# A change to a kernel

A Trainium2 kernel in raw Bass. Each change is traced through the code before it is run; then its result is given, and at the end why.

## The inputs

From the reference program:

~~~python
kernel_name = 'mk_sandwich_d1_jaxref_r4_36eee2'
~~~

The reference program's inputs, by name, type and shape:

~~~text
L0_attn_x: float32 [4, 1024, 512]
L0_attn_w_qkv: float32 [1536, 512]
L0_attn_b_qkv: float32 [1536]
L0_attn_w_out: float32 [512, 512]
L0_attn_b_out: float32 [512]
L0_ffn_gate_w: float32 [512, 1536]
L0_ffn_up_w: float32 [512, 1536]
L0_ffn_down_w: float32 [1536, 512]
L0_ffn_gate_scale: float32 [1536]
L0_ffn_up_scale: float32 [1536]
L0_ffn_down_scale: float32 [512]
~~~

## The kernel

This version passes the check below. Parts that the changes do not touch are left out, as marked.

~~~python
from contextlib import ExitStack
import numpy as np
import concourse.bass as bass
from concourse import mybir
F32 = mybir.dt.float32
F16 = mybir.dt.float16
U32 = mybir.dt.uint32
ALU = mybir.AluOpType
ACT = mybir.ActivationFunctionType
AX = mybir.AxisListType
P = 128
D = 512
KT = D // P
I = 1536
IT = I // P
H = 16
DH = D // H
HG = P // DH
TOK = 256
T = TOK // P
EPS = 1e-5
P_SHIFT = 20
EXPONENT = 0x7F800000
E4M3_TINY = 2.0 ** -6
E4M3_MAGIC = 1.5 * 2.0 ** 20
E4M3_OVER = 3.4028e38 / 455.0
LEAD = 14
STATE_SHIFT = 17
def sandwich(nc, x, w_qkv_t, b_qk, b_v, w_out_t, b_out, gate_w, up_w, down_w, gate_s, up_s, down_s,
             mask_c, decay_q_c, decay_k_c, lam_c, eye_c, out):
    units = x.shape[0] // TOK
    per_seq = 1024 // TOK
    chunks = T * per_seq
    x_u = x.rearrange("(n t p) d -> n p t d", t=T, p=P)
    out_u = out.rearrange("(n t p) d -> n t p d", t=T, p=P)
    with ExitStack() as ctx:
        def sb(name, shape, dt=F32):
            return ctx.enter_context(nc.sbuf_tensor(name, shape, dt))
        def sem(name):
            return ctx.enter_context(nc.semaphore(name))
        dram_qk = nc.dram_tensor("dram_qk", [units, 2, 2, P, KT * TOK], F16, kind="Internal").ap()
        dram_kd = nc.dram_tensor("dram_kd", [units, 2, P, KT * TOK], F16, kind="Internal").ap()
        dram_v = nc.dram_tensor("dram_v", [units, T, P, 2 * D], F16, kind="Internal").ap()
        w_pool = sb("w_pool", [P, KT * 3 * D])
        w_halves = w_pool[:, :].bitcast(F16).rearrange("p (s k n) -> p s k n", s=2, k=KT)
        wqkv_hi, wqkv_lo = w_halves[:, 0], w_halves[:, 1]
        h_hl = w_pool[:, 0:3072].bitcast(F16).rearrange("p (s k t) -> p s k t", s=2, k=IT)
        sil = w_pool[:, 3072:3584].rearrange("p (j t) -> p j t", j=2)
        y2 = w_pool[:, 3584:4608].rearrange("p (t d) -> p t d", t=T)
        h32 = w_pool[:, 4608:5632].rearrange("p (i n) -> p i n", i=2)
        wout_hl = sb("wout_hl", [P, 2, KT, D], F16)
        gate_q = sb("gate_q", [P, KT, I], F16)
        up_q = sb("up_q", [P, KT, I], F16)
        down_q = sb("down_q", [P, IT, D], F16)
        mask = sb("mask", [P, H, P])
        decay_q = sb("decay_q", [P, H])
        decay_k = sb("decay_k", [P, KT, P])
        lam = sb("lam", [P, KT])
        bqk = sb("bqk", [P, 3 * KT])
        bv = sb("bv", [P, D])
        bo = sb("bo", [P, D])
        ds_t = sb("ds_t", [P, D])
        gs_t = sb("gs_t", [P, IT])
        us_t = sb("us_t", [P, IT])
        small = sb("small", [P, 64])
        row_max = sb("row_max", [P, 12])
        row_sum = sb("row_sum", [P, 4])
        eps_t = sb("eps_t", [P, 2, T])
        qk_hl = sb("qk_hl", [P, 2, 2 * KT, TOK], F16)
        q32 = sb("q32", [P, 2, 2, TOK])
        kd32 = sb("kd32", [P, KT, TOK])
        kd_hl = sb("kd_hl", [P, 2, KT, TOK], F16)
        v32 = sb("v32", [P, T, D])
        vv = sb("vv", [P, T, 2 * D], F16)
        att_pool = sb("att_pool", [P, KT * 3 * D])
        f_pool = sb("f_pool", [P, 8192])
        pr_hl = att_pool[:, 4096:KT * 3 * D].bitcast(F16).rearrange("p (s h c) -> p s h c", s=2, h=H)
        w_stage = att_pool[:, :].rearrange("p (k n) -> p k n", k=KT)
        stacks = [half.bitcast(F16).rearrange("p (s h t) -> p s h t", s=2, h=H)
                  for half in (att_pool[:, 0:4096], f_pool[:, 0:4096])]
        kt_0 = sb("kt_0", [P, T, 2, D], F16)
        vva_0 = sb("vva_0", [P, T, 2 * D], F16)
        kt = [kt_0[:, :], f_pool[:, 4096:5120].bitcast(F16).rearrange("p (t s d) -> p t s d", t=T, s=2)]
        vva = [vva_0[:, :], f_pool[:, 5120:6144].bitcast(F16).rearrange("p (t c) -> p t c", t=T)]
        x1_hl = f_pool[:, 6144:8192].bitcast(F16).rearrange("p (u s k t) -> p u s k t", u=2, s=2, k=KT)
        f_stage = [f_pool[:, n * I:(n + 1) * I] for n in range(3)]
        f_magic = [f_pool[:, n * I:(n + 1) * I] for n in (3, 4)]
        qn_pool = sb("qn_pool", [P, 2 * KT * TOK])
        qn = qn_pool[:, :].bitcast(F16).rearrange("p (u s k t) -> p u s k t", u=2, s=2, k=KT)
        wout_stage = qn_pool[:, :].rearrange("p (k d) -> p k d", k=KT)
        state = sb("state", [P, KT, DH])
        state_d = sb("state_d", [P, KT, DH])
        state_hl = sb("state_hl", [P, 2, KT, P], F16)
        eye = state[:, :, :].rearrange("p k d -> p (k d)")
        ones = state_d[:, :, :].rearrange("p k d -> p (k d)")
        warm = ones.bitcast(F16)
        x_first = f_magic[0][:, 0:KT * TOK].rearrange("p (k t) -> p k t", k=KT)
        p32 = sb("p32", [P, 2, D])
        o32 = sb("o32", [P, T, D])
        o_t = sb("o_t", [P, 2, KT, TOK], F16)
        o_scale = sb("o_scale", [P, 2, 5, T])
        xr = sb("xr", [P, 3, T, D])
        y32 = sb("y32", [P, T, D])
        hl_1 = sb("hl_1", [P, T, 2, D], F16)
        stats = sb("stats", [P, 4, T, 6])
        mv = sb("mv", [P, 4, T, 2])
        rstd = sb("rstd", [P, 4, 3, T])
        bank = [ctx.enter_context(nc.psum_tensor(f"bank{n}", [P, D], F32)) for n in range(6)]
        att = ctx.enter_context(nc.psum_tensor("att", [P, 2 * D], F32))
        b_gate, b_up = bank[0], bank[1]
        b_t = [bank[2][:, :], bank[3][:, :]]
        b_s = [bank[4], bank[5]]
        b_y = [att[:, 0:D], att[:, D:2 * D]]
        w_in = [sem(f"w_in{k}") for k in range(KT)]
        eye_in = sem("eye_in")
        bias_in, tab_in, scl_in, wout_in, decay_in = (
            sem("bias_in"), sem("tab_in"), sem("scl_in"), sem("wout_in"), sem("decay_in"))
        f_in = [sem(f"f_in{n}") for n in range(3)]
        chain = sem("chain")
        w_max, w_max_all = sem("w_max"), sem("w_max_all")
        w_hi_d, w_lo_d, w_scale_d = sem("w_hi_d"), sem("w_lo_d"), sem("w_scale_d")
        row_max_d, row_sum_d, row_sum_mm, root_d, norms_d = (
            sem("row_max_d"), sem("row_sum_d"), sem("row_sum_mm"), sem("root_d"), sem("norms_d"))
        f_magic_d, f_sum_d, f_q_d = sem("f_magic_d"), sem("f_sum_d"), sem("f_q_d")
        wout_max, wout_max_all, wout_scale_d = sem("wout_max"), sem("wout_max_all"), sem("wout_scale_d")
        wout_hi_d, wout_lo_d = sem("wout_hi_d"), sem("wout_lo_d")
        eps_d = sem("eps_d")
        x_in = [sem("x_in0"), sem("x_in1")]
        x_first_in, x_first_mm, x_first_d, bv_in = sem("x_first_in"), sem("x_first_mm"), sem("x_first_d"), sem("bv_in")
        stack_in = [sem("stack_in0"), sem("stack_in1")]
        kt_in = [sem("kt_in0"), sem("kt_in1")]
        v_in = [sem("v_in0"), sem("v_in1")]
        q_in = [sem("q_in0"), sem("q_in1")]
        xr_in = [sem(f"xr_in{n}") for n in range(3)]
        x_turned = [sem("x_turned0"), sem("x_turned1")]
        o_turned = [sem(f"o_turned{t}") for t in range(T)]
        x1_turned = sem("x1_turned")
        q_spilled, k_spilled, kd_spilled = sem("q_spilled"), sem("k_spilled"), sem("kd_spilled")
        v_spilled = [sem(f"v_spilled{t}") for t in range(T)]
        stored = [sem(f"stored{t}") for t in range(T)]
        qk_mm, v_mm, score_mm, carry_mm, state_mm, att_mm = (
            sem("qk_mm"), sem("v_mm"), sem("score_mm"), sem("carry_mm"), sem("state_mm"), sem("att_mm"))
        out_mm, gate_mm, up_mm, down_mm = sem("out_mm"), sem("gate_mm"), sem("up_mm"), sem("down_mm")
        x_hi_d, x_lo_d = sem("x_hi_d"), sem("x_lo_d")
        q_d, q_hi_d, q_lo_d = sem("q_d"), sem("q_hi_d"), sem("q_lo_d")
        k_hi_d, k_lo_d, kd_d, kd_hi_d, kd_lo_d = (
            sem("k_hi_d"), sem("k_lo_d"), sem("kd_d"), sem("kd_hi_d"), sem("kd_lo_d"))
        v_d, v_hi_d, v_lo_d = sem("v_d"), sem("v_hi_d"), sem("v_lo_d")
        p_d, p_hi_d, p_lo_d = sem("p_d"), sem("p_hi_d"), sem("p_lo_d")
        state_0, carry_d, state_dec, state_u, state_hi_d, state_lo_d = (
            sem("state_0"), sem("carry_d"), sem("state_dec"), sem("state_u"), sem("state_hi_d"), sem("state_lo_d"))
        o_half_d, o_d, o_max_d, o_exp_d, o_div_d, o_mul_d, o_hi_d, o_lo_d = (
            sem("o_half_d"), sem("o_d"), sem("o_max_d"), sem("o_exp_d"), sem("o_div_d"), sem("o_mul_d"),
            sem("o_hi_d"), sem("o_lo_d"))
        y_d, x1_d, x1_hi_d, x1_lo_d = sem("y_d"), sem("x1_d"), sem("x1_hi_d"), sem("x1_lo_d")
        centred_d, last_d = sem("centred_d"), sem("last_d")
        silu_d, h_d, h_hi_d, h_lo_d, y2_d, fin_d = (
            sem("silu_d"), sem("h_d"), sem("h_hi_d"), sem("h_lo_d"), sem("y2_d"), sem("fin_d"))
        bn_d = [sem(f"bn_d{n}") for n in range(4)]
        mv_d = [sem(f"mv_d{n}") for n in range(4)]
        ve_d = [sem(f"ve_d{n}") for n in range(4)]
        pow_d = [sem(f"pow_d{n}") for n in range(4)]
        rs_d = [sem(f"rs_d{n}") for n in range(4)]
        nrm_d = [sem(f"nrm_d{n}") for n in range(4)]
        N_TAB, N_SCL = 3, 3
        LN_X, LN_Y, LN_X1, LN_Y2 = range(4)
        def at_least(engine, done, count):
            if count > 0:
                engine.wait_ge(done, count)
        def piece_in(n):
            w, k = (gate_w, up_w, down_w)[n // 4], n % 4
            if n < 8:
                return w[k * P:(k + 1) * P, :]
            return w[3 * k * P:3 * (k + 1) * P, :].rearrange("(c p) n -> p c n", p=P)
        def stage_for(n):
            return f_stage[n % 3] if n < 8 else f_stage[n % 3].rearrange("p (c n) -> p c n", n=D)
        def piece_out(n):
            if n < 8:
                return (gate_q, up_q)[n // 4][:, n % 4]
            return down_q[:, 3 * (n % 4):3 * (n % 4) + 3].rearrange("p c n -> p (c n)")
        UNIT_STEPS = {6: ((0, 0),), 7: ((0, 1),), 8: ((0, 2),), 9: ((0, 3),),
                      11: ((1, 0),), 12: ((1, 1), (1, 2)), 13: ((1, 3),)}
        def x_src(n):
            return xr[:, n % 2]
        def x_half(n):
            if n % 2:
                return hl_1[:, :]
            return p32[:, :].rearrange("p t d -> p (t d)").bitcast(F16).rearrange("p (t s d) -> p t s d", t=T, s=2)
        x_odd = xr[:, 2].rearrange("p t d -> p (t d)").bitcast(F16).rearrange("p (s k t) -> p s k t", s=2, k=KT)
        def x_mov(n):
            return x_odd if n % 2 else o_t[:, :]
        def o_mov(u):
            return o_t[:, :] if u else x1_hl[:, 1]
        def x_landed(n):
            return x_turned[n % 2], 32 * (n // 2 + 1)
        def qk_bank(n, i):
            if n < LEAD:
                return (b_t + b_y)[i]
            return (b_gate, b_up)[i % 2][:, :]
        def v_bank(n, t):
            return b_s[t][:, :] if n < LEAD else (b_gate, b_up)[t][:, :]
        def att_out(part):
            return att[:, :].rearrange("p (h s d) -> p h s d", s=2, d=DH)[:, :, part]
        def heads(g):
            return slice(HG * g, HG * (g + 1))
        def by_head(half):
            return half.rearrange("p (h c) -> p h c", h=HG)
        def over_d(table):
            return table.unsqueeze(2).to_broadcast([P, H, DH])
        def over_e(table):
            return table.unsqueeze(2).to_broadcast([P, KT, DH])
        last_tile = out_u[units - 1, T - 1]
        def cols(h):
            return slice(h * D // 2, (h + 1) * D // 2)
        def third(w, part, half):
            return w[:, 2 * half:2 * half + 2, part * D:(part + 1) * D]
        def strip(j):
            return slice(DH * j, DH * (j + 1))
        def has_carry(s, c):
            return (T * s + c) % chunks != 0
        def has_state(s, c):
            return (T * s + c) % chunks != chunks - 1
        def carries(s, c):
            n = T * s + c
            return n - (n + chunks - 1) // chunks
        def states(s, c):
            n = T * s + c
            return n - n // chunks
        block = ctx.enter_context(nc.Block())
        @block.sync
        def _(sp):
            def load_x(n):
                at_least(sp, x_lo_d, 2 * (n - 1))
                if n == 2:
                    sp.wait_ge(x_first_mm, 2)
                sp.dma_start(x_src(n), x_u[n]).then_inc(x_in[n % 2], 16)
            def turned(half, t):
                return half[:, :, t * P:(t + 1) * P]
            def turn_x(n):
                for t in range(T):
                    sp.wait_ge(x_lo_d, 2 * n + t + 1)
                    if t == 0:
                        at_least(sp, v_mm, 2 * (n - 1))
                    sp.dma_start_transpose(turned(x_mov(n).rearrange("p s k t -> p (s k) t"), t),
                                           x_half(n)[:, t].rearrange("p s d -> p (s d)")
                                           ).then_inc(x_turned[n % 2], 16)
            def turn_o_tile(s, t):
                sp.wait_ge(o_lo_d, 2 * s + t + 1)
                if s and t == 0:
                    sp.wait_ge(out_mm, 2 * s)
                    sp.wait_ge(v_mm, 2 * (LEAD + 1))
                sp.dma_start_transpose(turned(o_mov(s).rearrange("p s k t -> p (s k) t"), t),
                                       hl_1[:, t].rearrange("p s d -> p (s d)")).then_inc(o_turned[t], 16)
            def turn_o(s):
                for t in range(T):
                    turn_o_tile(s, t)
            def turn_x1(u):
                for t in range(T):
                    sp.wait_ge(x1_lo_d, 2 * u + t + 1)
                    if t == 0:
                        at_least(sp, up_mm, 6 * (u - 1))
                    sp.dma_start_transpose(turned(x1_hl[:, u % 2].rearrange("p s k t -> p (s k) t"), t),
                                           hl_1[:, t].rearrange("p s d -> p (s d)")).then_inc(x1_turned, 16)
            def spill_q(n):
                sp.wait_ge(q_lo_d, 2 * n + 2)
                for part in range(2):
                    sp.dma_start(dram_qk[n, 0, part], qk_hl[:, part, 0:KT].rearrange("p k t -> p (k t)")
                                 ).then_inc(q_spilled, 16)
            def spill_k(n):
                sp.wait_ge(k_lo_d, 2 * n + 2)
                for part in range(2):
                    sp.dma_start(dram_qk[n, 1, part], qk_hl[:, part, KT:2 * KT].rearrange("p k t -> p (k t)")
                                 ).then_inc(k_spilled, 16)
            def spill_kd(n):
                sp.wait_ge(kd_lo_d, 2 * n + 2)
                for part in range(2):
                    sp.dma_start(dram_kd[n, part], kd_hl[:, part].rearrange("p k t -> p (k t)")
                                 ).then_inc(kd_spilled, 16)
            def spill_v(n):
                for t in range(T):
                    sp.wait_ge(v_lo_d, 2 * n + t + 1)
                    sp.dma_start(dram_v[n, t], vv[:, t]).then_inc(v_spilled[t], 16)
            def may_load(s):
                if s >= 2:
                    sp.wait_ge(score_mm, 8 * (s - 1))
                    sp.wait_ge(carry_mm, carries(s - 1, 0))
                    sp.wait_ge(state_mm, states(s - 1, 0))
                    sp.wait_ge(att_mm, 2 * (s - 1))
                else:
                    sp.wait_ge(wout_lo_d, 1)
                    sp.wait_ge(*((f_q_d, 12) if s else (w_lo_d, 6)))
            def load_stack(s, which, parts):
                sp.wait_ge(*((k_spilled if which else q_spilled), 32 * (s + 1)))
                for r in range(4):
                    sp.dma_start(stacks[s % 2][DH * r:DH * (r + 1), which].rearrange("d (j g) t -> d j (g t)", g=KT),
                                 dram_qk[s, which, parts[r]].rearrange("(j d) f -> d j f", d=DH)
                                 ).then_inc(stack_in[s % 2], 16)
            def load_q(s):
                for part in range(2):
                    sp.dma_start(qn[:, s % 2, part].rearrange("p k t -> p (k t)"), dram_qk[s, 0, part]
                                 ).then_inc(q_in[s % 2], 16)
            def load_v(s):
                for t in range(T):
                    sp.wait_ge(v_spilled[t], 16 * (s + 1))
                sp.dma_start(vva[s % 2], dram_v[s].rearrange("t p c -> p t c")).then_inc(v_in[s % 2], 16)
            def load_kt(s):
                sp.wait_ge(kd_spilled, 32 * (s + 1))
                sp.dma_start_transpose(kt[s % 2].rearrange("p t s d -> p t (s d)"),
                                       dram_kd[s].rearrange("s p (g t) -> (s p g) t", g=KT)).then_inc(kt_in[s % 2], 16)
            def load_unit(s, step=None):
                if step in (None, 0):
                    if s != 2:
                        may_load(s)
                    load_stack(s, 1, (0, 0, 1, 1))
                if step in (None, 1):
                    load_stack(s, 0, (0, 1, 0, 1))
                if step in (None, 2):
                    load_q(s)
                    load_v(s)
                if step in (None, 3):
                    load_kt(s)
            def load_xr(s):
                if s < 2:
                    sp.wait_ge(x_lo_d, 2 * units)
                elif s == 2:
                    sp.wait_ge(v_mm, 2 * units)
                else:
                    sp.wait_ge(fin_d, 2 * (s - 2))
                sp.dma_start(xr[:, s % 3], x_u[s]).then_inc(xr_in[s % 3], 16)
            def store(v, t):
                sp.wait_ge(fin_d, 2 * v + t + 1)
                sp.dma_start(out_u[v, t], y2[:, t]).then_inc(stored[t], 16)
            def load_piece(n):
                at_least(sp, f_q_d, n - 2)
                sp.dma_start(stage_for(n), piece_in(n)).then_inc(f_in[n % 3], 16)
            def ahead(k):
                if k + 3 < units:
                    load_x(k + 3)
                if k:
                    spill_v(k - 1)
                    if 3 <= k + 2 < 12:
                        load_piece(k + 2)
                spill_q(k)
                spill_k(k)
                if k + 2 < units:
                    turn_x(k + 2)
                spill_kd(k)
                if k == 0:
                    sp.dma_start(bo[:, :], b_out).then_inc(wout_in, 16)
                    for dst, src in ((mask[:, :, :], mask_c), (decay_q[:, :], decay_q_c), (lam[:, :], lam_c)):
                        sp.dma_start(dst, src).then_inc(tab_in, 16)
            for t, landed in enumerate((x_first_in, x_in[0])):
                sp.dma_start(x_src(0)[:, t], x_u[0, :, t]).then_inc(landed, 16)
            for k in range(KT):
                sp.dma_start(w_stage[:, k], w_qkv_t[k * P:(k + 1) * P, :]).then_inc(w_in[k], 16)
            load_x(1)
            turn_x(0)
            sp.dma_start(decay_k[:, :], decay_k_c).then_inc(decay_in, 16)
            load_piece(0)
            load_x(2)
            load_piece(1)
            turn_x(1)
            load_piece(2)
            sp.dma_start(wout_stage, w_out_t.rearrange("(k p) n -> p k n", p=P)).then_inc(wout_in, 16)
            for k in range(LEAD):
                ahead(k)
                if k in UNIT_STEPS:
                    for unit, step in UNIT_STEPS[k]:
                        load_unit(unit, step)
            load_xr(0)
            spill_v(LEAD - 1)
            spill_q(LEAD)
            sp.wait_ge(score_mm, 8)
            load_unit(2, 0)
            load_unit(2, 1)
            turn_o_tile(0, 0)
            spill_k(LEAD)
            sp.wait_ge(state_mm, 2)
            load_unit(2, 3)
            turn_o_tile(0, 1)
            spill_kd(LEAD)
            spill_v(LEAD)
            sp.wait_ge(carry_mm, 1)
            sp.wait_ge(att_mm, 2)
            load_unit(2, 2)
            load_xr(1)
            spill_q(LEAD + 1)
            spill_k(LEAD + 1)
            turn_x1(0)
            turn_o(1)
            for s in range(2, units + 2):
                u, v = s - 1, s - 2
                if s == 2:
                    spill_v(units - 1)
                    spill_kd(units - 1)
                if v >= 1:
                    store(v - 1, 0)
                if s + 1 < units:
                    load_unit(s + 1)
                if v >= 1:
                    store(v - 1, 1)
                if s < units:
                    load_xr(s)
                if u < units:
                    turn_x1(u)
                if s < units:
                    turn_o(s)
            store(units - 1, 0)
            sp.wait_ge(last_d, 2)
            sp.dma_start(last_tile[:, cols(1)], y2[:, 1, cols(1)]).then_inc(stored[1], 16)
            sp.wait_ge(stored[0], 16 * units)
            sp.wait_ge(stored[1], 16 * (units + 1))
        @block.scalar
        def _(act):
            def w_hi(dst, src):
                nc.scalar.activation(dst, src, ACT.Copy, scale=small[:, 11:12]).then_inc(w_hi_d, 1)
            def normalised(ln, dst, src, t):
                return nc.scalar.activation(dst, src, ACT.Identity, scale=rstd[:, ln, 0, t:t + 1],
                                            bias=rstd[:, ln, 1, t:t + 1])
            def x_normalise_tile(n, t):
                act.wait_ge(rs_d[LN_X], n + 2 if n else t + 1)
                normalised(LN_X, x_src(n)[:, t], x_src(n)[:, t], t).then_inc(nrm_d[LN_X], 1)
            def x_normalise(n):
                for t in range(T):
                    x_normalise_tile(n, t)
            def x_hi_tile(n, t):
                act.wait_ge(nrm_d[LN_X], 2 * n + t + 1)
                nc.scalar.copy(x_half(n)[:, t, 0], x_src(n)[:, t]).then_inc(x_hi_d, 1)
            def x_first_tile(t):
                act.wait_ge(x_first_mm, t + 1)
                nc.scalar.copy(x_first[:, :, t * P:(t + 1) * P],
                               b_s[t].rearrange("p (k c) -> p k c", k=KT)).then_inc(x_first_d, 1)
            def x_hi(n):
                if n >= 2:
                    act.wait_ge(*x_landed(n - 2))
                for t in range(T):
                    x_hi_tile(n, t)
            def q_hi(n, i):
                act.wait_ge(qk_mm, 4 * n + i + 1)
                at_least(act, q_lo_d, 2 * (n - 1) + i + 1)
                if n == 0:
                    act.wait_ge(w_lo_d, 1)
                for j in range(2):
                    o = 2 * i + j
                    ins = nc.scalar.activation(q32[:, i, j], qk_bank(n, i)[:, j * TOK:(j + 1) * TOK],
                                               ACT.Identity, bias=bqk[:, o:o + 1],
                                               scale=1.0 if n else small[:, 11:12])
                ins.then_inc(q_d, 1)
                at_least(act, q_spilled, 32 * n)
                act.wait_ge(q_d, 2 * n + i + 1)
                nc.scalar.copy(qk_hl[:, 0, 2 * i:2 * i + 2].rearrange("p k t -> p (k t)"),
                               q32[:, i].rearrange("p k t -> p (k t)")).then_inc(q_hi_d, 1)
            def k_hi(n, i):
                act.wait_ge(qk_mm, 4 * n + i + 1)
                at_least(act, k_spilled, 32 * n)
                for j in range(2):
                    o = 2 * i + j
                    ins = nc.scalar.activation(qk_hl[:, 0, o], qk_bank(n, i)[:, j * TOK:(j + 1) * TOK],
                                               ACT.Identity, bias=bqk[:, o:o + 1])
                ins.then_inc(k_hi_d, 1)
            def kd_hi_half(n, i):
                at_least(act, kd_spilled, 32 * n)
                act.wait_ge(kd_d, 2 * n + i + 1)
                nc.scalar.copy(kd_hl[:, 0, 2 * i:2 * i + 2].rearrange("p k t -> p (k t)"),
                               kd32[:, 2 * i:2 * i + 2].rearrange("p k t -> p (k t)")).then_inc(kd_hi_d, 1)
            def kd_hi(n):
                for i in range(2):
                    kd_hi_half(n, i)
            def v_hi_tile(n, t):
                act.wait_ge(v_d, 2 * n + t + 1)
                at_least(act, v_spilled[t], 16 * n)
                nc.scalar.copy(vv[:, t].rearrange("p (h s d) -> p h s d", h=H, s=2)[:, :, 0],
                               v32[:, t].rearrange("p (h d) -> p h d", h=H)).then_inc(v_hi_d, 1)
            def v_hi(n):
                for t in range(T):
                    v_hi_tile(n, t)
            def probs_hi(s, c, half):
                if c and half == 0:
                    act.wait_ge(att_mm, 2 * s + 1)
                for g in range(2 * half, 2 * half + 2):
                    act.wait_ge(p_d, 8 * s + 4 * c + g + 1)
                    nc.scalar.copy(pr_hl[:, 0, heads(g)], by_head(p32[:, g % 2])).then_inc(p_hi_d, 1)
            def state_hi(s, c):
                if not has_state(s, c):
                    return
                n = states(s, c)
                act.wait_ge(state_u, n + 1)
                if has_carry(s, c):
                    act.wait_ge(carry_mm, carries(s, c) + 1)
                if n == 0:
                    act.wait_ge(state_0, 1)
                for j in range(HG):
                    ins = nc.scalar.activation(state_hl[strip(j), 0, :, strip(j)], state[strip(j)], ACT.Copy,
                                               scale=2.0 ** -STATE_SHIFT)
                ins.then_inc(state_hi_d, 1)
            def o_hi_tile(s, c):
                act.wait_ge(o_mul_d, s + 2 if s else c + 1)
                if s:
                    act.wait_ge(x1_turned, 32 * s)
                else:
                    act.wait_ge(*x_landed(units - 1))
                nc.scalar.activation(hl_1[:, c, 0], o32[:, c], ACT.Copy, scale=o_scale[:, s % 2, 3, c:c + 1]
                                     ).then_inc(o_hi_d, 1)
            def o_hi(s):
                for c in range(T):
                    o_hi_tile(s, c)
            def y_normalise(u, t):
                act.wait_ge(rs_d[LN_Y], 2 * u + t + 1)
                normalised(LN_Y, y32[:, t], y32[:, t], t).then_inc(nrm_d[LN_Y], 1)
            def x1_hi(u, t):
                act.wait_ge(rs_d[LN_X1], 2 * u + t + 1)
                act.wait_ge(o_turned[t], 16 * (u + 1))
                normalised(LN_X1, y32[:, t], xr[:, u % 3, t], t).then_inc(nrm_d[LN_X1], 1)
                normalised(LN_X1, hl_1[:, t, 0], xr[:, u % 3, t], t).then_inc(x1_hi_d, 1)
            def y2_normalise(v, t):
                act.wait_ge(rs_d[LN_Y2], 2 * v + t + 1)
                normalised(LN_Y2, y2[:, t], y2[:, t], t).then_inc(nrm_d[LN_Y2], 1)
            def silu(v, i):
                act.wait_ge(gate_mm, 6 * v + i + 1)
                if i:
                    act.wait_ge(h_d, 6 * v + i)
                for j in range(2):
                    ins = nc.scalar.activation(sil[:, j], b_gate[:, j * TOK:(j + 1) * TOK], ACT.Silu,
                                               scale=gs_t[:, 2 * i + j:2 * i + j + 1])
                ins.then_inc(silu_d, 1)
            def h_hi(v, i):
                act.wait_ge(h_d, 6 * v + i + 1)
                nc.scalar.copy(h_hl[:, 0, 2 * i:2 * i + 2].rearrange("p k t -> p (k t)"),
                               h32[:, i % 2]).then_inc(h_hi_d, 1)
# ... lines 530 to 654 left out
        def _(pe):
            def sum_rows():
                pe.wait_ge(eps_d, 3)
                pe.wait_ge(row_sum_d, 1)
                nc.tensor.matmul(b_gate[:, 0:4], ones, row_sum[:, :], start=True, stop=True).then_inc(row_sum_mm, 1)
            def spread(out, col):
                return nc.tensor.matmul(out, small[:, col:col + 1].to_broadcast([P, P]), eye, start=True, stop=True)
            def spread_w_max():
                pe.wait_ge(w_max, 1)
                spread(b_gate[:, 0:P], 5).then_inc(w_max_all, 1)
            def spread_wout_max():
                pe.wait_ge(wout_max, 1)
                for n in range(3):
                    ins = spread(b_up[:, n * P:(n + 1) * P], 20 + n)
                ins.then_inc(wout_max_all, 1)
            def constant_products(count):
                for n in range(count):
                    nc.tensor.matmul(b_up[:, 0:2 * P], warm[:, 0:P], warm, start=True, stop=True)
            def turn_first(t):
                pe.wait_ge(nrm_d[LN_X], t + 1)
                for k in range(KT):
                    ins = nc.tensor.transpose(b_s[t][:, k * P:(k + 1) * P], x_src(0)[:, t, k * P:(k + 1) * P], eye)
                ins.then_inc(x_first_mm, 1)
            def project_first(o):
                for k in range(KT):
                    ins = nc.tensor.matmul(qk_bank(0, o // 2)[:, o % 2 * TOK:(o % 2 + 1) * TOK],
                                           w_stage[:, k, o * P:(o + 1) * P], x_first[:, k], start=(k == 0),
                                           stop=(k == KT - 1))
                if o % 2:
                    ins.then_inc(qk_mm, 1)
# ... lines 685 to 722 left out
            def scores(s, c, half):
                if c == 0 and half == 0:
                    pe.wait_ge(stack_in[s % 2], 128 * (s // 2 + 1))
                    if s == 0:
                        pe.wait_ge(v_d, 2 * LEAD)
                for g in range(2 * half, 2 * half + 2):
                    at_least(pe, p_d, 8 * s + 4 * c + g - 1)
                    for j in range(HG):
                        ins = nc.tensor.matmul(b_s[g % 2][:, j * P:(j + 1) * P],
                                               stacks[s % 2][:, 1, KT * j + g, c * P:(c + 1) * P],
                                               stacks[s % 2][:, 0, KT * j + g, c * P:(c + 1) * P], start=True, stop=True)
                    ins.then_inc(score_mm, 1)
# ... lines 735 to 776 left out
            def project(u, t):
                pe.wait_ge(o_turned[t], 16 * (u + 1))
                if t == 0:
                    if u == 0:
                        pe.wait_ge(wout_lo_d, 1)
                    pe.wait_ge(o_d, 2 * u + 2)
                for k in range(KT):
                    for n, (a, b) in enumerate(((0, 0), (0, 1), (1, 0))):
                        ins = nc.tensor.matmul(b_y[t], o_mov(u)[:, a, k, t * P:(t + 1) * P], wout_hl[:, b, k],
                                               start=(k == 0 and n == 0), stop=(k == KT - 1 and n == 2))
                ins.then_inc(out_mm, 1)
# ... lines 788 to 828 left out
            def down_by_halves(v):
                pe.wait_ge(h_d, 6 * v + 6)
                for h, b in enumerate((b_up, b_gate)):
                    if h:
                        pe.wait_ge(y2_d, 2 * v + 1)
                    for k in range(IT):
                        for part in range(2):
                            ins = nc.tensor.matmul(b[:, cols(h)], h_hl[:, part, k, P:TOK], down_q[:, k, cols(h)],
                                                   start=(k == 0 and part == 0), stop=(k == IT - 1 and part == 1))
                    ins.then_inc(down_mm, 1)
            def ahead(k):
                if k == 3:
                    spread_wout_max()
                if k:
                    project_qk(k, 0)
                    project_qk(k, 1)
                project_qk(k, 2)
                project_qk(k, 3)
                if k == 12:
                    sum_rows()
                project_v(k, 0)
                project_v(k, 1)
# ... lines 851 to 939 left out
            def inverse_std(ln, val, cols):
                nc.gpsimd.tensor_tensor(rstd[:, ln, 2, cols], mv[:, ln, cols, 1], eps_t[:, 0, cols],
                                        ALU.add).then_inc(ve_d[ln], 1)
                pool.wait_ge(ve_d[ln], val)
                nc.gpsimd.tensor_tensor(rstd[:, ln, 0, cols], rstd[:, ln, 2, cols], eps_t[:, 1, cols],
                                        ALU.pow).then_inc(pow_d[ln], 1)
                pool.wait_ge(pow_d[ln], val)
                for t in range(T)[cols]:
                    ins = nc.gpsimd.tensor_scalar(rstd[:, ln, 1, t:t + 1], mv[:, ln, t, 0:1], -1.0,
                                                  rstd[:, ln, 0, t:t + 1], ALU.mult, ALU.mult)
                ins.then_inc(rs_d[ln], 1)
            def inverse_std_x(n):
                pool.wait_ge(mv_d[LN_X], 2 * n + 2)
                at_least(pool, nrm_d[LN_X], 2 * n)
                inverse_std(LN_X, n + 2, slice(0, T))
            def inverse_std_first(t):
                pool.wait_ge(mv_d[LN_X], t + 1)
                inverse_std(LN_X, t + 1, slice(t, t + 1))
            def inverse_std_of(ln, u, t):
                pool.wait_ge(mv_d[ln], 2 * u + t + 1)
                at_least(pool, x1_hi_d if ln == LN_X1 else nrm_d[ln], 2 * (u - 1) + t + 1)
                inverse_std(ln, 2 * u + t + 1, slice(t, t + 1))
            def x_lo(n):
                for t in range(T):
                    pool.wait_ge(x_hi_d, 2 * n + t + 1)
                    nc.gpsimd.tensor_tensor(x_half(n)[:, t, 1], x_src(n)[:, t], x_half(n)[:, t, 0], ALU.subtract
                                            ).then_inc(x_lo_d, 1)
            def q_lo(n, i):
                pool.wait_ge(q_hi_d, 2 * n + i + 1)
                nc.gpsimd.tensor_tensor(qk_hl[:, 1, 2 * i:2 * i + 2].rearrange("p k t -> p (k t)"),
                                        q32[:, i].rearrange("p k t -> p (k t)"),
                                        qk_hl[:, 0, 2 * i:2 * i + 2].rearrange("p k t -> p (k t)"),
                                        ALU.subtract).then_inc(q_lo_d, 1)
            def kd_lo_half(n, i):
                pool.wait_ge(kd_hi_d, 2 * n + i + 1)
                nc.gpsimd.tensor_tensor(kd_hl[:, 1, 2 * i:2 * i + 2].rearrange("p k t -> p (k t)"),
                                        kd32[:, 2 * i:2 * i + 2].rearrange("p k t -> p (k t)"),
                                        kd_hl[:, 0, 2 * i:2 * i + 2].rearrange("p k t -> p (k t)"),
                                        ALU.subtract).then_inc(kd_lo_d, 1)
            def kd_lo(n):
                for i in range(2):
                    kd_lo_half(n, i)
            def v_lo(n):
                for t in range(T):
                    pool.wait_ge(v_hi_d, 2 * n + t + 1)
                    halves = vv[:, t].rearrange("p (h s d) -> p h s d", h=H, s=2)
                    nc.gpsimd.tensor_tensor(halves[:, :, 1], v32[:, t].rearrange("p (h d) -> p h d", h=H),
                                            halves[:, :, 0], ALU.subtract).then_inc(v_lo_d, 1)
            def state_decay(s, c):
                if not has_state(s, c):
                    return
                at_least(pool, state_u, states(s, c))
                if has_carry(s, c):
                    nc.gpsimd.tensor_tensor(state_d[:, :], state[:, :], over_e(lam[:, :]), ALU.mult
                                            ).then_inc(state_dec, 1)
                else:
                    nc.gpsimd.memset(state_d[:, :], 0.0).then_inc(state_dec, 1)
            def probs_lo_block(s, c, g):
                pool.wait_ge(p_hi_d, 8 * s + 4 * c + g + 1)
                nc.gpsimd.tensor_tensor(pr_hl[:, 1, heads(g)], by_head(p32[:, g % 2]),
                                        pr_hl[:, 0, heads(g)], ALU.subtract).then_inc(p_lo_d, 1)
            def probs_lo(s, c, half):
                for g in range(2 * half, 2 * half + 2):
                    probs_lo_block(s, c, g)
            def residual(u, t):
                pool.wait_ge(nrm_d[LN_Y], 2 * u + t + 1)
                pool.wait_ge(xr_in[u % 3], 16 * (u // 3 + 1))
                nc.gpsimd.tensor_tensor(xr[:, u % 3, t], xr[:, u % 3, t], y32[:, t], ALU.add).then_inc(x1_d, 1)
            def x1_lo(u, t):
                pool.wait_ge(x1_hi_d, 2 * u + t + 1)
                nc.gpsimd.tensor_tensor(hl_1[:, t, 1], y32[:, t], hl_1[:, t, 0], ALU.subtract).then_inc(x1_lo_d, 1)
            def h_lo(v, i):
                pool.wait_ge(h_hi_d, 6 * v + i + 1)
                nc.gpsimd.tensor_tensor(h_hl[:, 1, 2 * i:2 * i + 2].rearrange("p k t -> p (k t)"), h32[:, i % 2],
                                        h_hl[:, 0, 2 * i:2 * i + 2].rearrange("p k t -> p (k t)"),
                                        ALU.subtract).then_inc(h_lo_d, 1)
            def last_root(val):
                nc.gpsimd.tensor_tensor(rstd[:, LN_Y2, 2, 1:2], mv[:, LN_Y2, 1:2, 1], eps_t[:, 0, 1:2],
                                        ALU.add).then_inc(ve_d[LN_Y2], 1)
                pool.wait_ge(ve_d[LN_Y2], val)
                nc.gpsimd.tensor_tensor(rstd[:, LN_Y2, 0, 1:2], rstd[:, LN_Y2, 2, 1:2], eps_t[:, 1, 1:2],
                                        ALU.pow).then_inc(pow_d[LN_Y2], 1)
            def final(v, t):
                pool.wait_ge(nrm_d[LN_Y2], 2 * v + t + 1)
                nc.gpsimd.tensor_tensor(y2[:, t], xr[:, v % 3, t], y2[:, t], ALU.add).then_inc(fin_d, 1)
# ... lines 1025 to 1133 left out
        def _(dve):
            links = [0]
            def link(ins):
                links[0] += 1
                ins.then_inc(chain, 1)
                dve.wait_ge(chain, links[0])
            def col(a, n=1):
                return small[:, a:a + n]
            def power_of_two(dst, src, low, high):
                link(nc.vector.tensor_scalar(dst.bitcast(U32), src.bitcast(U32), EXPONENT, None, ALU.bitwise_and))
                link(nc.vector.tensor_scalar(dst, dst, low, high, ALU.max, ALU.min))
# ... lines 1145 to 1171 left out
            def w_lo(n, lo, hi, src):
                dve.wait_ge(w_hi_d, n + 1)
                nc.vector.scalar_tensor_tensor(out=lo, in0=src, scalar=col(11), in1=hi, op0=ALU.mult,
                                               op1=ALU.subtract).then_inc(w_lo_d, 1)
            def magic(n):
                dve.wait_ge(f_in[n % 3], 16 * (n // 3 + 1))
                at_least(dve, f_q_d, n - 1)
                if n == 0:
                    dve.wait_ge(qk_mm, 2)
                buf = f_magic[n % 2]
                link(nc.vector.tensor_scalar(buf.bitcast(U32), f_stage[n % 3].bitcast(U32), EXPONENT, None,
                                             ALU.bitwise_and))
                nc.vector.tensor_scalar(buf, buf, E4M3_TINY, E4M3_MAGIC, ALU.max, ALU.mult).then_inc(f_magic_d, 1)
            def rounded_sum(n):
                dve.wait_ge(f_magic_d, n + 1)
                nc.vector.tensor_tensor(f_stage[n % 3], f_stage[n % 3], f_magic[n % 2], ALU.add).then_inc(f_sum_d, 1)
            def rounded(n):
                dve.wait_ge(f_sum_d, n + 1)
                nc.vector.tensor_tensor(piece_out(n), f_stage[n % 3], f_magic[n % 2], ALU.subtract
                                        ).then_inc(f_q_d, 1)
            def limits():
                dve.wait_ge(wout_in, 32)
                dve.wait_ge(scl_in, 16 * N_SCL)
                nc.vector.tensor_reduce(col(21), gs_t[:, :], AX.X, ALU.max, apply_absolute_value=True)
                nc.vector.tensor_reduce(col(22), us_t[:, :], AX.X, ALU.max, apply_absolute_value=True)
                nc.vector.tensor_reduce(col(20), wout_stage.rearrange("p k n -> p (k n)"), AX.X, ALU.max,
                                        apply_absolute_value=True).then_inc(wout_max, 1)
            def scale_wout():
                dve.wait_ge(wout_max_all, 1)
                link(nc.vector.tensor_reduce(col(36, 3), b_up[:, 0:3 * P].rearrange("p (n q) -> p n q", n=3), AX.X,
                                             ALU.max))
                power_of_two(col(16), col(36), 2.0 ** -60, 2.0 ** 100)
                link(nc.vector.tensor_scalar(col(17), col(16), 2.0 ** -13, None, ALU.mult))
                nc.vector.tensor_tensor(col(13), col(13), col(17), ALU.mult)
                nc.vector.reciprocal(col(18), col(17)).then_inc(wout_scale_d, 1)
                dve.wait_ge(wout_scale_d, 1)
            def split_wout():
                dve.wait_ge(wout_hi_d, 1)
                nc.vector.scalar_tensor_tensor(out=wout_hl[:, 1], in0=wout_stage, scalar=col(18),
                                               in1=wout_hl[:, 0], op0=ALU.mult, op1=ALU.subtract
                                               ).then_inc(wout_lo_d, 1)
            def row_limit(n):
                dve.wait_ge(f_q_d, n + 1)
                ins = nc.vector.tensor_reduce(row_max[:, n:n + 1], piece_out(n), AX.X, ALU.max,
                                              apply_absolute_value=True)
                ins.then_inc(row_max_d, 1)
            def row_sums():
                dve.wait_ge(row_max_d, 12)
                link(nc.vector.tensor_reduce(col(24), row_max[:, :], AX.X, ALU.max))
                link(nc.vector.tensor_scalar(col(25), col(24), E4M3_OVER, 0.0, ALU.mult, ALU.mult))
                link(nc.vector.tensor_tensor(row_max[:, 0:8], row_max[:, 0:8], row_max[:, 0:8], ALU.mult))
                link(nc.vector.tensor_reduce(row_sum[:, 0:2], row_max[:, 0:8].rearrange("p (w k) -> p w k", w=2), AX.X,
                                             ALU.add))
                nc.vector.tensor_scalar(row_sum[:, 2:4], row_sum[:, 0:2], 0.0, col(25), ALU.mult, ALU.add
                                        ).then_inc(row_sum_d, 1)
            def norms():
                dve.wait_ge(row_sum_mm, 1)
                nc.vector.tensor_scalar(col(26, 4), b_gate[:, 0:4], 1.0, None, ALU.mult).then_inc(norms_d, 1)
                dve.wait_ge(norms_d, 1)
                link(nc.vector.tensor_scalar(col(24), col(26), 2.0 ** -60, None, ALU.add))
                nc.vector.tensor_scalar(col(50), col(27), 2.0 ** -60, col(24), ALU.add, ALU.mult).then_inc(norms_d, 1)
            def scale_h():
                dve.wait_ge(root_d, 1)
                link(nc.vector.reciprocal(col(52), col(51)))
                link(nc.vector.tensor_tensor(col(53), col(37), col(38), ALU.mult))
                link(nc.vector.scalar_tensor_tensor(out=col(54), in0=col(52), scalar=float(D), in1=col(53),
                                                    op0=ALU.mult, op1=ALU.mult))
                power_of_two(col(55), col(54), 2.0 ** -60, 2.0 ** 100)
                link(nc.vector.tensor_scalar(col(56), col(55), 2.0 ** -14, None, ALU.mult))
                link(nc.vector.reciprocal(col(57), col(56)))
                nc.vector.tensor_scalar(us_t[:, :], us_t[:, :], col(57), None, ALU.mult)
                link(nc.vector.tensor_scalar(ds_t[:, :], ds_t[:, :], col(56), col(28), ALU.mult, ALU.add))
            def moments(ln, val, src, t):
                nc.vector.bn_stats(stats[:, ln, t], src).then_inc(bn_d[ln], 1)
                dve.wait_ge(bn_d[ln], val)
                if ln == LN_X:
                    at_least(dve, rs_d[ln], (val - 1) // 2 + 1 if val > T else 0)
                else:
                    at_least(dve, rs_d[ln], val - T)
                nc.vector.bn_aggr(mv[:, ln, t], stats[:, ln, t]).then_inc(mv_d[ln], 1)
            def moments_x(n):
                dve.wait_ge(x_in[n % 2], 16 * (n // 2 + 1))
                for t in range(T):
                    moments(LN_X, 2 * n + t + 1, x_src(n)[:, t], t)
# ... lines 1256 to 1276 left out
            def v_sum(n, t):
                dve.wait_ge(v_mm, 2 * n + t + 1)
                at_least(dve, v_lo_d, 2 * (n - 1) + t + 1)
                nc.vector.tensor_tensor(v32[:, t], v_bank(n, t), bv[:, :], ALU.add).then_inc(v_d, 1)
            def masked(s, c, half):
                for g in range(2 * half, 2 * half + 2):
                    dve.wait_ge(score_mm, 8 * s + 4 * c + g + 1)
                    at_least(dve, p_lo_d, 8 * s + 4 * c + g - 1)
                    nc.vector.tensor_tensor(by_head(p32[:, g % 2]), by_head(b_s[g % 2][:, :]),
                                            mask[:, heads(g)], ALU.mult).then_inc(p_d, 1)
            def o_heads(c):
                return o32[:, c].rearrange("p (h d) -> p h d", d=DH)
# ... lines 1289 to 1305 left out
            def state_lo(s, c):
                if not has_state(s, c):
                    return
                dve.wait_ge(state_hi_d, states(s, c) + 1)
                for j in range(HG):
                    r = strip(j)
                    ins = nc.vector.scalar_tensor_tensor(out=state_hl[r, 1, :, r], in0=state[r],
                                                         scalar=2.0 ** -STATE_SHIFT, in1=state_hl[r, 0, :, r],
                                                         op0=ALU.mult, op1=ALU.subtract)
                ins.then_inc(state_lo_d, 1)
            def out_sum(s, c):
                n = 2 * s + c + 1
                dve.wait_ge(att_mm, n)
                if has_carry(s, c):
                    dve.wait_ge(carry_d, carries(s, c) + 1)
                    ins = nc.vector.tensor_tensor(o_heads(c), att_out(0), o_heads(c), ALU.add)
                else:
                    at_least(dve, o_lo_d, 2 * s)
                    ins = nc.vector.tensor_scalar(o_heads(c), att_out(0), 1.0, None, ALU.mult)
                ins.then_inc(o_half_d, 1)
                dve.wait_ge(o_half_d, n)
                nc.vector.tensor_tensor(o_heads(c), att_out(1), o_heads(c), ALU.add).then_inc(o_d, 1)
            def o_max(s, c):
                dve.wait_ge(o_d, 2 * s + c + 1)
                nc.vector.tensor_reduce(o_scale[:, s % 2, 0, c:c + 1], o32[:, c], AX.X, ALU.max,
                                        apply_absolute_value=True).then_inc(o_max_d, 1)
            def scale_o(s, tiles, val):
                sc = o_scale[:, s % 2, :, tiles]
                dve.wait_ge(o_max_d, 2 * s + tiles.stop)
                nc.vector.tensor_scalar(sc[:, 1].bitcast(U32), sc[:, 0].bitcast(U32), EXPONENT, None,
                                        ALU.bitwise_and).then_inc(o_exp_d, 1)
                dve.wait_ge(o_exp_d, val)
                nc.vector.tensor_scalar(sc[:, 2], sc[:, 1], 2.0 ** -60, 2.0 ** -14, ALU.max, ALU.mult
                                        ).then_inc(o_div_d, 1)
                dve.wait_ge(o_div_d, val)
                nc.vector.tensor_scalar(sc[:, 4], sc[:, 2], col(13), None, ALU.mult)
                nc.vector.reciprocal(sc[:, 3], sc[:, 2]).then_inc(o_mul_d, 1)
            def o_lo_tile(s, c):
                dve.wait_ge(o_hi_d, 2 * s + c + 1)
                nc.vector.scalar_tensor_tensor(out=hl_1[:, c, 1], in0=o32[:, c],
                                               scalar=o_scale[:, s % 2, 3, c:c + 1], in1=hl_1[:, c, 0],
                                               op0=ALU.mult, op1=ALU.subtract).then_inc(o_lo_d, 1)
            def o_lo(s):
                for c in range(T):
                    o_lo_tile(s, c)
            def y_moments(u, t):
                dve.wait_ge(out_mm, 2 * u + t + 1)
                at_least(dve, x1_lo_d, 2 * (u - 1) + t + 1)
                nc.vector.scalar_tensor_tensor(out=y32[:, t], in0=b_y[t], scalar=o_scale[:, u % 2, 4, t:t + 1],
                                               in1=bo[:, :], op0=ALU.mult, op1=ALU.add).then_inc(y_d, 1)
                dve.wait_ge(y_d, 2 * u + t + 1)
                moments(LN_Y, 2 * u + t + 1, y32[:, t], t)
            def x1_moments(u, t):
                dve.wait_ge(x1_d, 2 * u + t + 1)
                moments(LN_X1, 2 * u + t + 1, xr[:, u % 3, t], t)
            def product(v, i):
                dve.wait_ge(up_mm, 6 * v + i + 1)
                dve.wait_ge(silu_d, 6 * v + i + 1)
                if i >= 2:
                    dve.wait_ge(h_lo_d, 6 * v + i - 1)
                for j in range(2):
                    ins = nc.vector.scalar_tensor_tensor(out=h32[:, i % 2, j * TOK:(j + 1) * TOK],
                                                         in0=b_up[:, j * TOK:(j + 1) * TOK],
                                                         scalar=us_t[:, 2 * i + j:2 * i + j + 1], in1=sil[:, j],
                                                         op0=ALU.mult, op1=ALU.mult)
                ins.then_inc(h_d, 1)
            def y2_scale(v, t):
                dve.wait_ge(down_mm, 2 * v + t + 1)
                at_least(dve, stored[t], 16 * v)
                nc.vector.tensor_tensor(y2[:, t], (b_gate, b_up)[t][:, :], ds_t[:, :], ALU.mult
                                        ).then_inc(y2_d, 1)
            def last_part(h):
                dve.wait_ge(down_mm, 2 * units + h)
                nc.vector.tensor_tensor(y2[:, 1, cols(h)], (b_up, b_gate)[h][:, cols(h)], ds_t[:, cols(h)], ALU.mult).then_inc(y2_d, 1)
                dve.wait_ge(y2_d, 2 * units + h)
                nc.vector.bn_stats(stats[:, LN_Y, h], y2[:, 1, cols(h)]).then_inc(bn_d[LN_Y2], 1)
# ... lines 1382 to 1394 left out
            def y2_moments(v, t):
                dve.wait_ge(y2_d, 2 * v + t + 1)
                moments(LN_Y2, 2 * v + t + 1, y2[:, t], t)
# ... lines 1398 to 1541 left out
    def rows(a):
        return a.reshape(H // HG, HG).repeat(DH, axis=1).T
# ... lines 1544 to 1550 left out
def kernel(L0_attn_x, L0_attn_w_qkv, L0_attn_b_qkv, L0_attn_w_out, L0_attn_b_out, L0_ffn_gate_w, L0_ffn_up_w,
# ... lines 1552 to 1554 left out
    def rows(a):
        return np.broadcast_to(a[None, :], (P, a.shape[0]))
    def columns(a):
        return a.reshape(-1, P).T
# ... lines 1559 to 1577 left out
    for name, a in laid.items():
        a = np.ascontiguousarray(a)
        arrays[f"in_{name}"] = a
        args[name] = nc.dram_tensor(f"in_{name}", a.shape, mybir.dt.from_np(a.dtype), kind="ExternalInput").ap()
    args["out"] = nc.dram_tensor("out_x", (x.shape[0] * x.shape[1], D), F32, kind="ExternalOutput").ap()
# ... lines 1583 to 1586 left out
~~~

## The check

Each version is built for the chip and then run in the instruction-level simulator with its race detector on. The run must end, and the outputs must be finite and agree with the reference within bounds. A version can fail by a data race, a semaphore race, a deadlock, NaN or inf, wrong values, a read of memory that it has not written, or a refusal by the build. The simulator fills memory that was never written with NaN and refuses most reads of bytes that still belong to an earlier tile.

## Change 1, to the kernel above

~~~diff
--- before.py
+++ after.py
@@ -178,7 +178,7 @@
             if n < 8:
                 return (gate_q, up_q)[n // 4][:, n % 4]
             return down_q[:, 3 * (n % 4):3 * (n % 4) + 3].rearrange("p c n -> p (c n)")
-        UNIT_STEPS = {6: ((0, 0),), 7: ((0, 1),), 8: ((0, 2),), 9: ((0, 3),),
+        UNIT_STEPS = {2: ((0, 0),), 3: ((0, 1),), 4: ((0, 3),), 6: ((0, 2),),
                       11: ((1, 0),), 12: ((1, 1), (1, 2)), 13: ((1, 3),)}
         def x_src(n):
             return xr[:, n % 2]
@@ -287,7 +287,6 @@
                     sp.wait_ge(state_mm, states(s - 1, 0))
                     sp.wait_ge(att_mm, 2 * (s - 1))
                 else:
-                    sp.wait_ge(wout_lo_d, 1)
                     sp.wait_ge(*((f_q_d, 12) if s else (w_lo_d, 6)))
             def load_stack(s, which, parts):
                 sp.wait_ge(*((k_spilled if which else q_spilled), 32 * (s + 1)))
@@ -296,6 +295,8 @@
                                  dram_qk[s, which, parts[r]].rearrange("(j d) f -> d j f", d=DH)
                                  ).then_inc(stack_in[s % 2], 16)
             def load_q(s):
+                if s == 0:
+                    sp.wait_ge(wout_lo_d, 1)
                 for part in range(2):
                     sp.dma_start(qn[:, s % 2, part].rearrange("p k t -> p (k t)"), dram_qk[s, 0, part]
                                  ).then_inc(q_in[s % 2], 16)
~~~

### Trace

1. The diff, hunk by hunk.
   - Hunk 1: `UNIT_STEPS` moves unit 0. The K stack (step 0) goes from k=6 to 2, the Q stack (step 1) from 7 to 3, `load_kt` (step 3) from 9 to 4, and `load_q`/`load_v` (step 2) from 8 to 6. It touches `stacks[0]`, `kt_0`, `qn[:, 0]`, `vva_0`, `stack_in[0]`, `kt_in[0]`, `q_in[0]` and `v_in[0]`. Unit 1 stays at 11 to 13.
   - Hunk 2: `may_load` drops `sp.wait_ge(wout_lo_d, 1)` for s=0 and s=1.
   - Hunk 3: `load_q` gains that wait for s=0.

2. Is `stacks[0]` free at k=2? It is `att_pool[:, 0:4096]`, which lies under `w_stage`. `third` gives 3 parts times 2 halves, so 6 `w_lo` calls. `may_load(0)` still waits `w_lo_d` 6. Each `w_lo` waits `w_hi_d`, so the ACT reads are covered too. The maxima reads come earlier, because `w_hi` needs the scale in `small[:, 11:12]`.

3. `project_first` on PE also reads `w_stage`. Its increments go to `qk_mm`. `k_hi(0, 1)` waits for `qk_mm` 4, and SP waited `k_lo_d` 2 in `spill_k(0)`. The body of `k_lo` is left out, but ahead(2) adds `turn_x(4)`, which waits `v_mm` 6. Matmuls complete in program order, as the Trainium skill's TensorE page says, so PE was past slot 0 by then. That closes the PE reads.

4. Did the removed `wout_lo_d` wait guard anything else in the stack region? `wout_stage` is `qn_pool`, a separate tensor. `pr_hl` begins at `att_pool` column 4096, outside the stack. No printed reader of columns 0:4096 depends on the wout split.

5. Are the DRAM sources written? At k=2, `load_stack(0, 1, ...)` waits `k_spilled` 32, while spills 0, 1 and 2 share that semaphore. Could spill 1 or 2 fill the count for spill 0? The Trainium skill's DMA page warns of exactly this sharing. However, `k_hi(1, 0)` has `at_least(act, k_spilled, 32 * n)`, which is 32, before producing data for spill 1. `k_hi(2, ...)` waits 64. Spill 0's two DMAs have therefore landed in full before spill 1 is issued.

6. The same question arises for Q at k=3. `q_hi(n)` waits `q_spilled` 32n before writing `qk_hl`, and `spill_q(n)` needs `q_lo_d`, which follows `q_hi_d`. At k=3 the count is already at least 96. For KD at k=4, `kd_hi_half(4, ...)` waits `kd_spilled` 128, so 32 is met only by spill 0. For V at k=6, `spill_v(0)` ran in ahead(1), and `v_hi_tile(n, t)` waits `v_spilled[t]` 16n. Each wait names one landed set.

7. Destinations of the other steps: `kt_0` and `vva_0` are tensors of their own, with no printed alias, and unit 0 is their first fill. `qn[:, 0]` is the first half of `wout_stage`. Its last reader is `split_wout`, which signals `wout_lo_d`. The new wait stands in front of both DMAs in `load_q(0)`. The ACT high half comes before it through `wout_hi_d`.

8. Does unit 1 lose a guard? `load_q(1)` writes `qn[:, 1]`, the second half of `wout_stage`, at k=12 with no wait of its own. SP executed `wout_lo_d` 1 at k=6, earlier on the same sequencer, so the fact holds by then. `stacks[1]` lies on `f_pool[:, 0:4096]`, and `may_load(1)` keeps `f_q_d` 12.

9. Can SP block earlier? At k=2, `w_lo_d` 6 is met, since ahead(2) already needed V products. The spill waits at k=2, 3, 4 and 6 ask for counts that ahead(k) already implied. `wout_lo_d` is waited on after ahead(6), the same place as before, after SP has issued the same turns and spills. `spread_wout_max` runs in PE's ahead(3). The DVE slot order for the split is left out, but SP's position relative to it does not move.

10. Consumers and counts: `stack_in[0]` still gets 8 DMAs of 16, making 128, and `scores(0, ...)` waits 128. `kt_in[0]` now rises before `q_in[0]` and `v_in[0]`, but these are distinct semaphores, each with its old total. The attend bodies are left out. `load_kt` is a transposing DMA that now sits among the x turns at k=4. All printed transposes are issued from SP, so there is a single transposing stream, and the skill's corruption between two streams does not arise.

11. Later trips: for s=2, `load_unit(2, ...)` skips `may_load` and uses its explicit waits. From s=3 on, the first branch of `may_load` is unchanged.

12. Weighing: no fault was found. The riskiest new access is the K stack written over `w_stage` at k=2. It is closed by `(w_lo_d, 6)` together with `at_least(sp, v_mm, 2 * (n - 1))` in `turn_x(4)`. The moved guard for `qn` is closed by the new wait in `load_q`. The forecast is that the version passes.

Verdict before the run: it passes the check (chance of passing: 93 in 100).

### Result

The version passed the check. It also gave the right result on a Trainium2 chip.

## Why change 1 passed

A near version deadlocked:

~~~text
DeadlockException: Deadlock detected!
simulate(): machine quiescent with 7 timeline(s) still parked — deadlock:
  Core 0: SP waits for DVE, DVE waits for SP.
  Core 0: SP is stuck at I-141 (EventSemaphore, just before kernel.py:295): wout_lo_d (Sem131) is 0 and must be >= 1. DVE I-14391 (TensorScalarPtr, kernel.py:1210) would add 1, but comes 35 instructions after I-14339, where DVE is stuck.
  Core 0: DVE is stuck at I-14339 (BNStats, kernel.py:1245): x_in0 (Sem133) is 48 and must be >= 64. SP I-147 (DMACopy, kernel.py:236) would add 16, but comes 5 instructions after I-141, where SP is stuck; 4 more instructions would add to it.
[cut]
~~~

From that version to this one:

~~~diff
--- before.py
+++ after.py
@@ -179,5 +179,5 @@
                 return (gate_q, up_q)[n // 4][:, n % 4]
             return down_q[:, 3 * (n % 4):3 * (n % 4) + 3].rearrange("p c n -> p (c n)")
-        UNIT_STEPS = {2: ((0, 0),), 3: ((0, 1),), 6: ((0, 2),), 7: ((0, 3),),
+        UNIT_STEPS = {2: ((0, 0),), 3: ((0, 1),), 4: ((0, 3),), 6: ((0, 2),),
                       11: ((1, 0),), 12: ((1, 1), (1, 2)), 13: ((1, 3),)}
         def x_src(n):
@@ -288,5 +288,4 @@
                     sp.wait_ge(att_mm, 2 * (s - 1))
                 else:
-                    sp.wait_ge(wout_lo_d, 1)
                     sp.wait_ge(*((f_q_d, 12) if s else (w_lo_d, 6)))
             def load_stack(s, which, parts):
@@ -297,4 +296,6 @@
                                  ).then_inc(stack_in[s % 2], 16)
             def load_q(s):
+                if s == 0:
+                    sp.wait_ge(wout_lo_d, 1)
                 for part in range(2):
                     sp.dma_start(qn[:, s % 2, part].rearrange("p k t -> p (k t)"), dram_qk[s, 0, part]
~~~

The easiest place to break it is the wait for `wout_lo_d`. In the near version `may_load(0)` ran it after `ahead(2)`, because step (0, 0) had moved to k=2. SP stopped at I-141 with `wout_lo_d` at 0. DVE, 35 instructions short of the increment, was stuck in BNStats needing `x_in0` at 64. By `16 * (n // 2 + 1)` that is x tile set 6, which `load_x(k + 3)` issues in `ahead(3)`, behind SP's own wait. The rule comes from the code and the message: a queue must not wait for work that needs a load it issues later.

This version removes the wait from `may_load` and puts it in `load_q` under `if s == 0`. Step (0, 2) runs at k=6, so the wait again follows `ahead(6)`, where the passing kernel had it; x 6 to 9 are issued by then.

Dropping it earlier is sound. Steps 0 and 1 write `stacks[0]`, over `w_stage`, guarded by `(w_lo_d, 6)` and, for PE's reads, by the `v_mm` wait in `turn_x`. `kt_0` is its own tensor. Only `qn` lies over `wout_stage`, and both its fills follow the wait: `load_q(0)` at once, `load_q(1)` at k=12 on the same queue.

The trace in hindsight. The forecast was right. Steps 7 to 9 decided it: `qn` is the buffer the wait protects, and SP meets the wait after `ahead(6)` as before. Step 9 did not name the x loads behind that position; the near run shows that they matter.

Step 3 is false in "`k_hi(0, 1)` waits for `qk_mm` 4". By `4 * n + i + 1` that call would wait for 2; the value 4 belongs to i=3, the second K half. Step 5's `k_hi(1, 0)` has the same slip: the K halves are i=2 and i=3. Its wait on `k_spilled` does not depend on i, so its conclusion holds. The closure by `turn_x(4)`, `v_mm` 6, stands.

Step 2's six `w_lo` calls, and steps 3 and 9 on the order in PE, DVE and `project_v`, rested partly on left-out lines. The pass settles for the simulator that `w_lo_d` reaches 6 and that no race was found; the chip run gave the right result.

To carry over. When a buffer load is moved earlier on a DMA-issuing queue, check for each wait that moves with it whether the awaited engine first needs a load that this queue issues later, and keep each wait in front of the load whose buffer it protects.
